# Two-layer per-batch adapter matmul with residuals: five hand-synchronised engine programs, interleaved batches, split float32r products

A Trainium2 kernel in raw Bass, reviewed for correctness before it was run.

## The reference

~~~python
import numpy as np
import jax
import jax.numpy as jnp
def _softmax(x, axis=-1):
    return jax.nn.softmax(x, axis=axis)
def _gelu(x):
    return jax.nn.gelu(x, approximate=True)
def _silu(x):
    return jax.nn.silu(x)
def _sigmoid(x):
    return jax.nn.sigmoid(x)
def _layernorm(x, axis=-1, eps=1e-05):
    m = jnp.mean(x, axis=axis, keepdims=True)
    v = jnp.var(x, axis=axis, keepdims=True)
    return (x - m) / jnp.sqrt(v + eps)
def _scatter_add(tgt, idx, src, axis=0):
    return tgt.at[idx].add(src)
def _segment_sum(src, seg, n):
    return jax.ops.segment_sum(src, seg, n)
kernel_name = 'mk_cond_resid_d2_seqx_r4_fa9c6d'
def setup_inputs(seed: int=0):
    np.random.seed(seed)
    _w = jnp.asarray
    def _rec_inputs():
        import jax
        import jax.numpy as jnp
        _rk = jax.random.key(seed)
        x = -7.109e-05 + 0.9999 * jax.random.normal(jax.random.fold_in(_rk, 1), (8, 256, 1024), jnp.float32)
        _lenS = 256 - jax.random.randint(jax.random.fold_in(_rk, 7), (8,), 0, max(1, 256 // 4) + 1, jnp.int32)
        _lenS2 = 256 - jax.random.randint(jax.random.fold_in(_rk, 8), (8,), 0, max(1, 256 // 4) + 1, jnp.int32)
        itok_B_1_14 = jax.random.randint(jax.random.fold_in(_rk, 11), (8,), 1, 15, jnp.int32)
        itok_B_3_7 = jax.random.randint(jax.random.fold_in(_rk, 12), (8,), 3, 8, jnp.int32)
        return (x, itok_B_1_14, itok_B_3_7)
    x, itok_B_1_14, itok_B_3_7 = _rec_inputs()
    def _L0_cond_setup():
        import jax, jax.numpy as jnp
        import numpy as np
        B, S, D_IN = (8, 512, 1024)
        A, D_OUT = (16, 1024)
        key = jax.random.key(seed)
        k1, k2, k3 = jax.random.split(key, 3)
        x = jax.random.normal(k1, (B, S, D_IN), dtype=jnp.float32)
        weight = jax.random.normal(k2, (A, D_OUT, D_IN), dtype=jnp.float32) * 0.02
        adapter_ids = jax.random.randint(k3, (B,), 0, A, dtype=jnp.int64)
        return {'x': x, 'weight': weight, 'adapter_ids': adapter_ids}
    _L0_cond_all = _L0_cond_setup()
    _L0_cond_in = {k: v for k, v in _L0_cond_all.items() if k in ('weight',)}
    del _L0_cond_all
    def _L1_cond_setup():
        import jax, jax.numpy as jnp
        import numpy as np
        MAX_LORAS, OUT, IN = (8, 1024, 1024)
        B, S = (4, 512)
        key = jax.random.key(seed)
        k1, k2, k3 = jax.random.split(key, 3)
        x = jax.random.normal(k1, (B, S, IN), dtype=jnp.float32)
        weight = jax.random.normal(k2, (MAX_LORAS, OUT, IN), dtype=jnp.float32) * 0.02
        adapter_ids = jax.random.randint(k3, (B,), 0, MAX_LORAS, dtype=jnp.int32)
        return {'x': x, 'weight': weight, 'adapter_ids': adapter_ids}
    _L1_cond_all = _L1_cond_setup()
    _L1_cond_in = {k: v for k, v in _L1_cond_all.items() if k in ('weight',)}
    del _L1_cond_all
    return {'x': x, 'itok_B_1_14': itok_B_1_14, 'itok_B_3_7': itok_B_3_7, 'L0_cond_weight': _L0_cond_in['weight'], 'L1_cond_weight': _L1_cond_in['weight']}
def reference(x, itok_B_1_14, itok_B_3_7, L0_cond_weight, L1_cond_weight):
    import jax
    import jax.numpy as jnp
    def _L0_cond_ref(x, weight, adapter_ids):
        import jax, jax.numpy as jnp
        import numpy as np
        B, S, D_IN = (8, 512, 1024)
        A, D_OUT = (16, 1024)
        w = weight[adapter_ids]
        return jnp.einsum('bij,bkj->bik', x, w)
    def _L1_cond_ref(x, weight, adapter_ids):
        import jax, jax.numpy as jnp
        import numpy as np
        MAX_LORAS, OUT, IN = (8, 1024, 1024)
        B, S = (4, 512)
        w = weight[adapter_ids]
        return jnp.einsum('bsi,boi->bso', x, w)
    x = x + _L0_cond_ref(x, L0_cond_weight, itok_B_1_14)
    x = x + _L1_cond_ref(x, L1_cond_weight, itok_B_3_7)
    return x
_drawn_inputs = setup_inputs
def setup_inputs(seed=0):
    import zlib
    import numpy as np
    out = dict(_drawn_inputs(seed))
    spreads = {}
    factors = {}
    for name, (base, spread) in spreads.items():
        noise = np.random.default_rng([zlib.crc32(name.encode()), seed]).standard_normal(out[name].shape)
        drawn = base * np.exp(spread * noise) if base else spread * noise
        out[name] = jnp.asarray(drawn.astype(out[name].dtype))
    for name, factor in factors.items():
        out[name] = (out[name] * factor).astype(out[name].dtype)
    return out
~~~

## The kernel

A first version; none has passed the check yet.

The kernel computes `x + x·W0[id0]ᵀ` and then the same with `W1[id1]` for eight batches, as sixteen stages in which one batch's first layer alternates with an earlier batch's second layer. Weights arrive in 32-row blocks and VectorE transposes them. ScalarE and GpSimd split them into float32r high and low parts, and TensorE accumulates three products per tile to keep near-fp32 accuracy. Rings, double buffers and running semaphore counts let all five engines overlap across stage boundaries, and the two output halves are stored separately as they finish.

~~~python
from contextlib import ExitStack
import concourse.bass as bass
from concourse import mybir
from concourse.alu_op_type import AluOpType as ALU
F32 = mybir.dt.float32
F32R = mybir.dt.float32r
P = 128
QUADRANTS = 4
BLOCK = P // QUADRANTS
BANK = 512
RING = 4
LEAD = 3
def residual_adapters(nc, x, ids0, ids1, weights0, weights1, out):
    B, S, D = x.shape
    A0, A1 = weights0.shape[0], weights1.shape[0]
    ROWS = S // P
    TILES = D // P
    HALVES = D // BANK
    PAIRS = TILES // 2
    UNITS = HALVES * PAIRS
    WIDE = D // QUADRANTS
    LAST = 2 * B - 1
    ADDS = HALVES * ROWS
    COPIES = ROWS
    W_DMA = 16 * QUADRANTS
    assert ROWS == 2 and HALVES == 2 and PAIRS == RING and TILES * BLOCK == WIDE
    with ExitStack() as ctx:
        def sb(name, shape, dtype):
            return ctx.enter_context(nc.sbuf_tensor(name, shape, dtype))
        def sem(name):
            return ctx.enter_context(nc.semaphore(name))
        raw = [[sb(f"raw{s}{h}", [P, BANK // BLOCK, WIDE], F32) for h in range(HALVES)] for s in range(2)]
        turned = sb("turned", [P, RING, 2, BANK], F32)
        w_hi = sb("w_hi", [P, RING, 2, BANK], F32R)
        w_lo = sb("w_lo", [P, RING, 2, BANK], F32R)
        x_rows = sb("x_rows", [P, ROWS, D], F32)
        mid_rows = sb("mid_rows", [P, ROWS, D], F32)
        rows = [sb(f"rows{s}", [P, ROWS, D], F32) for s in range(2)]
        out_rows = sb("out_rows", [P, ROWS, D], F32)
        a_hi = [sb(f"a_hi{s}", [P, TILES, S], F32R) for s in range(2)]
        a_lo = [sb(f"a_lo{s}", [P, TILES, S], F32R) for s in range(2)]
        ident = sb("ident", [P, P], F32)
        acc = [[ctx.enter_context(nc.psum_tensor(f"acc{h}{i}", [P, BANK], F32)) for i in range(ROWS)]
               for h in range(HALVES)]
        turn = [ctx.enter_context(nc.psum_tensor(f"turn{g}", [P, 2, S], F32)) for g in range(PAIRS)]
        raw_landed = [[sem(f"raw_landed{s}{h}") for h in range(HALVES)] for s in range(2)]
        start_landed = sem("start_landed")
        x_landed = sem("x_landed")
        x1_landed = sem("x1_landed")
        zeroed = sem("zeroed")
        ident_ready = sem("ident_ready")
        w_turned = sem("w_turned")
        w_hi_ready = sem("w_hi_ready")
        w_lo_ready = sem("w_lo_ready")
        a_turned = sem("a_turned")
        a_hi_ready = sem("a_hi_ready")
        a_lo_ready = sem("a_lo_ready")
        rows_ready = sem("rows_ready")
        multiplied = sem("multiplied")
        added = sem("added")
        stored = [sem(f"stored{h}") for h in range(HALVES)]
        block = ctx.enter_context(nc.Block())
        @block.sync
        def _(sp):
            def load_weights(weights, adapter, parity, h, first=0, last=WIDE, landed=None):
                for q in range(QUADRANTS):
                    sp.dma_start(
                        raw[parity][h][BLOCK * q:BLOCK * (q + 1), :, first:last],
                        weights[adapter, BANK * h:BANK * (h + 1), WIDE * q + first:WIDE * q + last]
                        .rearrange("(b k) j -> k b j", k=BLOCK),
                    ).then_inc(landed or raw_landed[parity][h], 16)
            def adapter_of(ids, b, count):
                return sp.value_load(ids[0:1, bass.ds(b, 1)], min_val=0, max_val=count - 1)
            def next_weights(stage, parity, weights, adapter, h):
                sp.wait_ge(w_turned, UNITS * stage + PAIRS * (h + 1))
                load_weights(weights, adapter, parity, h)
            def store(b, stage, h):
                sp.wait_ge(added, ADDS * stage + ROWS * (h + 1))
                sp.dma_start(out[b, :, BANK * h:BANK * (h + 1)].rearrange("(i p) k -> p i k", p=P),
                             out_rows[:, :, BANK * h:BANK * (h + 1)]).then_inc(stored[h], 16)
            adapter = adapter_of(ids0, 0, A0)
            load_weights(weights0, adapter, 0, 0, 0, WIDE // 2, start_landed)
            load_weights(weights0, adapter, 0, 0, WIDE // 2, WIDE)
            load_weights(weights0, adapter, 0, 1)
            sp.dma_start(mid_rows[:, :, :], x[1].rearrange("(i p) j -> p i j", p=P)).then_inc(x1_landed, 16)
            adapter = adapter_of(ids0, 1, A0)
            load_weights(weights0, adapter, 1, 0)
            load_weights(weights0, adapter, 1, 1)
            adapter = adapter_of(ids1, 0, A1)
            next_weights(0, 0, weights1, adapter, 0)
            next_weights(0, 0, weights1, adapter, 1)
            with sp.Fori(0, B - 2) as b:
                sp.wait_ge(rows_ready, COPIES * (2 * b + 2))
                sp.dma_start(x_rows[:, :, :], x[b + 2].rearrange("(i p) j -> p i j", p=P)).then_inc(x_landed, 16)
                adapter = adapter_of(ids0, b + 2, A0)
                next_weights(2 * b + 1, 1, weights0, adapter, 0)
                next_weights(2 * b + 1, 1, weights0, adapter, 1)
                adapter = adapter_of(ids1, b + 1, A1)
                next_weights(2 * b + 2, 0, weights1, adapter, 0)
                store(b, 2 * b + 2, 0)
                next_weights(2 * b + 2, 0, weights1, adapter, 1)
                store(b, 2 * b + 2, 1)
            adapter = adapter_of(ids1, B - 1, A1)
            next_weights(LAST - 2, 1, weights1, adapter, 0)
            next_weights(LAST - 2, 1, weights1, adapter, 1)
            for h in range(HALVES):
                store(B - 2, LAST - 1, h)
            for h in range(HALVES):
                store(B - 1, LAST, h)
            for h in range(HALVES):
                sp.wait_ge(stored[h], 16 * B)
        @block.vector
        def _(dve):
            def turn_weights(stage, parity, u):
                h, pair = u // PAIRS, u % PAIRS
                if isinstance(stage, int) and stage == 0:
                    if u == 0:
                        dve.wait_ge(start_landed, W_DMA)
                    if u in (PAIRS // 2, PAIRS):
                        dve.wait_ge(raw_landed[0][h], W_DMA)
                elif pair == 0:
                    dve.wait_ge(raw_landed[parity][h], (stage + 2 - parity) * (W_DMA // 2))
                if not (isinstance(stage, int) and stage == 0 and u < RING):
                    dve.wait_ge(w_lo_ready, UNITS * stage + u + 1 - RING)
                nc.vector.transpose(
                    turned[:, u % RING, :, :].rearrange("p t (b k) -> p t b k", k=BLOCK),
                    raw[parity][h][:, :, 2 * BLOCK * pair:2 * BLOCK * (pair + 1)]
                    .rearrange("p b (t r) -> p t b r", t=2),
                ).then_inc(w_turned, 1)
            def row_remainders(stage, parity, g):
                dve.wait_ge(a_hi_ready, PAIRS * stage + g + 1)
                nc.vector.tensor_tensor(a_lo[parity][:, 2 * g:2 * g + 2, :], turn[g][:, :, :],
                                        a_hi[parity][:, 2 * g:2 * g + 2, :].bitcast(F32),
                                        ALU.subtract).then_inc(a_lo_ready, 1)
            def add_rows(stage, parity, h, result):
                dve.wait_ge(multiplied, UNITS * stage + PAIRS * (h + 1))
                for i in range(ROWS):
                    quads = slice(QUADRANTS // HALVES * h, QUADRANTS // HALVES * (h + 1))
                    nc.vector.tensor_tensor(
                        result[:, i, :].rearrange("p (q t r) -> p q t r", q=QUADRANTS, r=BLOCK)[:, quads],
                        acc[h][i][:, :].rearrange("p (q t r) -> p q t r", t=TILES, r=BLOCK),
                        rows[parity][:, i, :].rearrange("p (t q r) -> p q t r", q=QUADRANTS, r=BLOCK)[:, quads],
                        ALU.add).then_inc(added, 1)
            def run_stage(stage, parity, result, before, batch=None, last=False):
                for u in range(UNITS):
                    v = (u + LEAD) % UNITS
                    if u + LEAD < UNITS:
                        turn_weights(stage, parity, v)
                    elif not last:
                        turn_weights(stage + 1, 1 - parity, v)
                    if u == 0 and before is not None:
                        if before is out_rows:
                            dve.wait_ge(stored[1], 16 * batch)
                        add_rows(stage - 1, 1 - parity, 1, before)
                    if u == PAIRS:
                        if result is out_rows:
                            dve.wait_ge(stored[0], 16 * batch)
                        else:
                            dve.wait_ge(rows_ready, COPIES * (stage + 2))
                        add_rows(stage, parity, 0, result)
                    if 1 <= u <= PAIRS and not last:
                        row_remainders(stage + 1, 1 - parity, u - 1)
            for u in range(LEAD):
                turn_weights(0, 0, u)
            for g in range(PAIRS):
                row_remainders(0, 0, g)
            run_stage(0, 0, mid_rows, None)
            run_stage(1, 1, mid_rows, mid_rows)
            run_stage(2, 0, out_rows, mid_rows, batch=0)
            with dve.Fori(1, B - 1) as b:
                run_stage(2 * b + 1, 1, mid_rows, out_rows, batch=b - 1)
                run_stage(2 * b + 2, 0, out_rows, mid_rows, batch=b)
            run_stage(LAST, 1, out_rows, out_rows, batch=B - 1, last=True)
            add_rows(LAST, 1, 1, out_rows)
        @block.scalar
        def _(act):
            def round_weights(stage, u):
                if not (isinstance(stage, int) and stage == 0 and u < RING):
                    act.wait_ge(multiplied, UNITS * stage + u + 1 - RING)
                act.wait_ge(w_turned, UNITS * stage + u + 1)
                nc.scalar.copy(w_hi[:, u % RING, :, :], turned[:, u % RING, :, :]).then_inc(w_hi_ready, 1)
            def round_rows(stage, parity, g):
                act.wait_ge(a_turned, PAIRS * stage + g + 1)
                nc.scalar.copy(a_hi[parity][:, 2 * g:2 * g + 2, :], turn[g][:, :, :]).then_inc(a_hi_ready, 1)
            def bring_rows(parity, source, i):
                nc.scalar.copy(rows[parity][:, i, :].rearrange("p (t q r) -> p t q r", q=QUADRANTS, r=BLOCK),
                               source[:, i, :].rearrange("p (q t r) -> p t q r", q=QUADRANTS, r=BLOCK)
                               ).then_inc(rows_ready, 1)
            def run_stage(stage, parity, source, landed, last=False):
                for u in range(UNITS):
                    if u + LEAD < UNITS:
                        round_weights(stage, u + LEAD)
                    elif not last:
                        round_weights(stage + 1, u + LEAD - UNITS)
                    if u == 0 and not last:
                        if landed:
                            act.wait_ge(*landed)
                        if not (isinstance(stage, int) and stage == 0):
                            act.wait_ge(added, ADDS * stage)
                    if u < ROWS and not last:
                        bring_rows(1 - parity, source, u)
                    if 1 <= u <= PAIRS and not last:
                        round_rows(stage + 1, 1 - parity, u - 1)
            act.dma_start(x_rows[:, :, :], x[0].rearrange("(i p) j -> p i j", p=P)).then_inc(x_landed, 16)
            act.wait_ge(x_landed, 16)
            for i in range(ROWS):
                bring_rows(0, x_rows, i)
            for g in range(PAIRS):
                round_rows(0, 0, g)
            for u in range(LEAD):
                round_weights(0, u)
            run_stage(0, 0, mid_rows, (x1_landed, 16))
            with act.Fori(0, B - 2) as b:
                run_stage(2 * b + 1, 1, mid_rows, None)
                run_stage(2 * b + 2, 0, x_rows, (x_landed, 16 * (b + 2)))
            run_stage(LAST - 2, 1, mid_rows, None)
            run_stage(LAST - 1, 0, mid_rows, None)
            run_stage(LAST, 1, None, None, last=True)
        @block.gpsimd
        def _(pool):
            nc.gpsimd.memset(ident[:, :], 0.0).then_inc(zeroed, 1)
            pool.wait_ge(zeroed, 1)
            nc.gpsimd.affine_select(out=ident[:, :], in_=ident[:, :], compare_op=ALU.not_equal, fill=1.0, base=0,
                                    pattern=[[-1, P]], channel_multiplier=1).then_inc(ident_ready, 1)
            with pool.Fori(0, (LAST + 1) * UNITS // RING) as turn_of_ring:
                for slot in range(RING):
                    pool.wait_ge(w_hi_ready, RING * turn_of_ring + slot + 1)
                    nc.gpsimd.tensor_tensor(w_lo[:, slot, :, :], turned[:, slot, :, :],
                                            w_hi[:, slot, :, :].bitcast(F32), ALU.subtract).then_inc(w_lo_ready, 1)
        @block.tensor
        def _(pe):
            def turn_rows(parity, g):
                for t in (2 * g, 2 * g + 1):
                    for i in range(ROWS):
                        done = pe.transpose(turn[g][:, t % 2, P * i:P * (i + 1)], rows[parity][:, i, P * t:P * (t + 1)],
                                            ident[:, :])
                done.then_inc(a_turned, 1)
            def multiply(stage, parity, u):
                h, pair = u // PAIRS, u % PAIRS
                if h == 0:
                    pe.wait_ge(a_lo_ready, PAIRS * stage + pair + 1)
                if pair == 0 and not (isinstance(stage, int) and stage == 0):
                    pe.wait_ge(added, ADDS * (stage - 1) + ROWS * (h + 1))
                pe.wait_ge(w_lo_ready, UNITS * stage + u + 1)
                for t in range(2):
                    for i in range(ROWS):
                        mine = slice(P * i, P * (i + 1))
                        tile = 2 * pair + t
                        hi, lo = a_hi[parity][:, tile, mine], a_lo[parity][:, tile, mine]
                        first, last = tile == 0, tile == TILES - 1
                        pe.matmul(acc[h][i][:, :], hi, w_hi[:, u % RING, t, :], start=first, stop=False)
                        pe.matmul(acc[h][i][:, :], hi, w_lo[:, u % RING, t, :], start=False, stop=False)
                        done = pe.matmul(acc[h][i][:, :], lo, w_hi[:, u % RING, t, :], start=False, stop=last)
                done.then_inc(multiplied, 1)
            def run_stage(stage, parity, last=False):
                for u in range(UNITS):
                    multiply(stage, parity, u)
                    if 1 <= u <= PAIRS and not last:
                        if u == 1:
                            pe.wait_ge(rows_ready, COPIES * (stage + 2))
                        turn_rows(1 - parity, u - 1)
            pe.wait_ge(ident_ready, 1)
            pe.wait_ge(rows_ready, COPIES)
            for g in range(PAIRS):
                turn_rows(0, g)
            run_stage(0, 0)
            with pe.Fori(0, B - 2) as b:
                run_stage(2 * b + 1, 1)
                run_stage(2 * b + 2, 0)
            run_stage(LAST - 2, 1)
            run_stage(LAST - 1, 0)
            run_stage(LAST, 1, last=True)
def kernel(x, itok_B_1_14, itok_B_3_7, L0_cond_weight, L1_cond_weight):
    import numpy as np
    import concourse.bacc as bacc
    from concourse.bass_utils import run_bass_kernel_spmd
    nc = bacc.Bacc("TRN2", target_bir_lowering=False, num_devices=1)
    arrays = {
        "x": np.ascontiguousarray(x),
        "ids0": np.ascontiguousarray(itok_B_1_14).reshape(1, -1),
        "ids1": np.ascontiguousarray(itok_B_3_7).reshape(1, -1),
        "weights0": np.ascontiguousarray(L0_cond_weight),
        "weights1": np.ascontiguousarray(L1_cond_weight),
    }
    ins = [nc.dram_tensor(n, a.shape, mybir.dt.from_np(a.dtype), kind="ExternalInput").ap()
           for n, a in arrays.items()]
    out = nc.dram_tensor("out", arrays["x"].shape, F32, kind="ExternalOutput").ap()
    residual_adapters(nc, *ins, out)
    return run_bass_kernel_spmd(nc, [arrays], core_ids=[0]).results[0]["out"]
~~~

## The check

The check is the build for the chip, then a run in the instruction-level simulator with its race detector on. The run must end, and the outputs must be finite and agree with the reference within bounds. The ways it can end:

A. it passes
B. a data race: two accesses to the same memory (SBUF, PSUM or DRAM) that nothing orders, a PSUM bank conflict among them
C. a semaphore race: a wait that different increments can meet, or an increment or clear that is not ordered with a wait and can change what the wait sees
D. deadlock or hang: instructions wait on each other for ever, whether the build finds the cycle, the simulator stops, or the run times out
E. NaN or inf turns up in an output or on the way
F. wrong values: finite, but they differ from the reference by more than the check allows
G. a read of memory that was never written or still holds another tile's data, or an access out of bounds
H. the build refuses the kernel: no space, an operand or instruction that the hardware rules do not allow, or a check of the builder such as low-precision accumulation
I. the chip stops the program with an error

## The review, before the run

**Layout.** `raw` partition 32q+k holds row 512h+32b+k, columns 256q+j. After the 32×32 block transposes, tile `2*pair+t` carries input 256q+32·tile+r on partition 32q+r. `bring_rows` permutes x the same way, and `add_rows` undoes it. This is safe.

**Space.** SBUF use is about 184.5 KiB per partition. PSUM holds four `acc` and four `turn` tensors of 2 KiB each, which fills all eight banks.

**Weight ring.**
- `turned` is rewritten after `w_lo_ready >= n-3`, which follows both the ScalarE and GpSimd reads.
- `w_hi` waits for `multiplied >= n-3`. `w_lo` inherits that wait through `w_hi_ready`.

These are safe.

**Raw weights.** Each load adds 64. Stage 2 waits for (2+2)·32 = 128 and stage 3 for (3+1)·32 = 128. The split first load uses `start_landed` for columns 0–127 and `raw_landed[0][0]` for the rest. Reloads wait for `w_turned`. This is safe.

**PSUM.**
- `acc[h]` restarts only after `added >= 4(stage-1)+2(h+1)`.
- Each accumulation group has its own bank, so the bank-wide clear of written bits described in the Trainium skill's PSUM page harms no neighbour.
- `turn[g]` is rewritten after the `a_lo_ready` wait in `multiply`. ScalarE and VectorE reads of it are ordered by `a_hi_ready`.

**Rows.**
- `rows` is overwritten after `added >= 4*stage`.
- `mid_rows` is overwritten after `rows_ready >= 2(stage+2)`.
- `x_rows` is reloaded after `rows_ready >= 2(2b+2)`.

These are safe.

**Output rows: the least trusted place.** VectorE's `run_stage` uses one `batch` argument for two waits:
- At `u == 0`, `dve.wait_ge(stored[1], 16 * batch)` protects the second half of the *previous* stage's result.
- At `u == PAIRS`, `dve.wait_ge(stored[0], 16 * batch)` protects the first half of *this* stage's result.

Inside the loop each call uses only one of them:
- Stage 2b+1 passes `batch=b-1` with `before=out_rows`. Batch b-1 is pending, so b-1 earlier stores are required. This is correct.
- Stage 2b+2 passes `batch=b` with `result=out_rows`, so b earlier stores are required. This is correct.

The final call, `run_stage(LAST, 1, out_rows, out_rows, batch=B - 1, last=True)`, uses both waits with `batch` = 7. At `u == 0` VectorE waits for `stored[1] >= 112`, then would run `add_rows(14, 0, 1, out_rows)`, the second half of batch 6.

SP's loop runs b = 0..5, so `stored[1]` has reached 6·16 = 96. The seventh increment comes from `store(B - 2, LAST - 1, 1)`, which waits for `added >= 4·14 + 2·2 = 60`.

At that moment `added` is 56 for stages 0–13 plus 2 for stage 14's first half, which is 58. The missing two increments come from the `add_rows` behind VectorE's wait. VectorE waits on SP and SP waits on VectorE. The correct threshold there is 96.

Nothing else increments either semaphore. TensorE also stops, at its second-half `added >= 60` wait in stage 15.

A second flaw hides behind this one. The closing `add_rows(LAST, 1, 1, out_rows)` has no wait of its own for batch 6's second-half store (`stored[1] >= 112`). If only the threshold were lowered to 96, that write could overlap the DMA still reading `out_rows`. It is not reached in this version.

**Rest of liveness.** Stages 0–14 advance. SP's order of loads and stores always has its producers ahead of it, and VectorE's stored waits there are satisfiable.

**Numerics and initialisation.** High and low parts with three products recover nearly fp32 accuracy. Each group's first matmul uses `start=True`, and the identity is filled under `zeroed`.

**Build risk.** `value_load` from a DRAM access pattern, register-valued waits, the 4-D VectorE transpose and float32r outputs on three engines could be refused. None is clearly forbidden.

Chances: A 3%, B 4%, C 2%, D 78%, E 1%, F 2%, G 1%, H 8%, I 1%.

Forecast: D

## The result

The version deadlocked.

~~~text
DeadlockException: Deadlock detected!
simulate(): machine quiescent with 7 timeline(s) still parked — deadlock:
  core 0 I-1049: parked on SemWait { wait: SyncWait { sync_type: semaphore, id: 109, ant_name: Some("w_turned"), wait_mode: sem_ge_imm, wait_value: Some(125), wait_reg: None }, receive_overhead_ns: 8 }
  core 0 I-1051: parked on DeviceAcquire { device: Engine { engine: Activation, component: WAIT_STAGE }, role: OTHER, parts: DeviceParts { mask: 65535, mode: 0 } }
  core 0 I-1076: parked on SemWait { wait: SyncWait { sync_type: semaphore, id: 110, ant_name: Some("w_hi_ready"), wait_mode: sem_ge_reg, wait_value: None, wait_reg: Some("Pool_tmp_1073") }, receive_overhead_ns: 35 }
  core 0 I-1078: parked on DeviceAcquire { device: Engine { engine: Pool, component: WAIT_STAGE }, role: OTHER, parts: DeviceParts { mask: 65535, mode: 0 } }
  core 0 I-1885: parked on SemWait { wait: SyncWait { sync_type: semaphore, id: 117, ant_name: Some("added"), wait_mode: sem_ge_imm, wait_value: Some(60), wait_reg: None }, receive_overhead_ns: 12 }
  core 0 I-457: parked on SemWait { wait: SyncWait { sync_type: semaphore, id: 117, ant_name: Some("added"), wait_mode: sem_ge_imm, wait_value: Some(60), wait_reg: None }, receive_overhead_ns: 0 }
  core 0 I-733: parked on SemWait { wait: SyncWait { sync_type: semaphore, id: 119, ant_name: Some("stored1"), wait_mode: sem_ge_imm, wait_value: Some(112), wait_reg: None }, receive_overhead_ns: 11 }
  Core 0: DVE waits for SP, SP waits for DVE.
  The program has branches, so an instruction said to be still to come may never run.
  Core 0: DVE is stuck at I-733 (EventSemaphore, just before kernel.py:139): stored1 (Sem119) is 96 and must be >= 112. SP I-457 (DMACopy, kernel.py:79) would add 16, but SP is stuck at it; 1 more instruction would add to it.
  Core 0: SP is stuck at I-457 (DMACopy, kernel.py:79): added (Sem117) is 58 and must be >= 60. DVE I-734 (TensorTensor, kernel.py:139) would add 1, but comes 1 instruction after I-733, where DVE is stuck; 5 more instructions would add to it.
  Core 0: PL is stuck at I-1076 (TensorTensor, kernel.py:228): w_hi_ready (Sem110) is 124 and must be >= 125. ACT I-1049 (TensorCopy, kernel.py:181) would add 1, but ACT is stuck at it; 3 more instructions would add to it.
  Core 0: ACT is stuck at I-1049 (TensorCopy, kernel.py:181): w_turned (Sem109) is 124 and must be >= 125. DVE I-738 (StreamTranspose, kernel.py:125) would add 1, but comes 4 instructions after I-733, where DVE is stuck; 3 more instructions would add to it.
[cut]
~~~

## The repair

A later version passed the same check. Against the failing version:

~~~diff
--- before.py
+++ after.py
@@ -132,7 +132,9 @@
                 nc.vector.tensor_tensor(a_lo[parity][:, 2 * g:2 * g + 2, :], turn[g][:, :, :],
                                         a_hi[parity][:, 2 * g:2 * g + 2, :].bitcast(F32),
                                         ALU.subtract).then_inc(a_lo_ready, 1)
-            def add_rows(stage, parity, h, result):
+            def add_rows(stage, parity, h, result, batch):
+                if result is out_rows and not (isinstance(batch, int) and batch == 0):
+                    dve.wait_ge(stored[h], 16 * batch)
                 dve.wait_ge(multiplied, UNITS * stage + PAIRS * (h + 1))
                 for i in range(ROWS):
                     quads = slice(QUADRANTS // HALVES * h, QUADRANTS // HALVES * (h + 1))
@@ -141,37 +143,33 @@
                         acc[h][i][:, :].rearrange("p (q t r) -> p q t r", t=TILES, r=BLOCK),
                         rows[parity][:, i, :].rearrange("p (t q r) -> p q t r", q=QUADRANTS, r=BLOCK)[:, quads],
                         ALU.add).then_inc(added, 1)
-            def run_stage(stage, parity, result, before, batch=None, last=False):
+            def run_stage(stage, parity, result, before, last=False):
                 for u in range(UNITS):
                     v = (u + LEAD) % UNITS
                     if u + LEAD < UNITS:
                         turn_weights(stage, parity, v)
                     elif not last:
                         turn_weights(stage + 1, 1 - parity, v)
-                    if u == 0 and before is not None:
-                        if before is out_rows:
-                            dve.wait_ge(stored[1], 16 * batch)
-                        add_rows(stage - 1, 1 - parity, 1, before)
+                    if u == 0 and before:
+                        add_rows(stage - 1, 1 - parity, 1, *before)
                     if u == PAIRS:
-                        if result is out_rows:
-                            dve.wait_ge(stored[0], 16 * batch)
-                        else:
+                        if result[0] is mid_rows:
                             dve.wait_ge(rows_ready, COPIES * (stage + 2))
-                        add_rows(stage, parity, 0, result)
+                        add_rows(stage, parity, 0, *result)
                     if 1 <= u <= PAIRS and not last:
                         row_remainders(stage + 1, 1 - parity, u - 1)
             for u in range(LEAD):
                 turn_weights(0, 0, u)
             for g in range(PAIRS):
                 row_remainders(0, 0, g)
-            run_stage(0, 0, mid_rows, None)
-            run_stage(1, 1, mid_rows, mid_rows)
-            run_stage(2, 0, out_rows, mid_rows, batch=0)
+            run_stage(0, 0, (mid_rows, 0), None)
+            run_stage(1, 1, (mid_rows, 1), (mid_rows, 0))
+            run_stage(2, 0, (out_rows, 0), (mid_rows, 1))
             with dve.Fori(1, B - 1) as b:
-                run_stage(2 * b + 1, 1, mid_rows, out_rows, batch=b - 1)
-                run_stage(2 * b + 2, 0, out_rows, mid_rows, batch=b)
-            run_stage(LAST, 1, out_rows, out_rows, batch=B - 1, last=True)
-            add_rows(LAST, 1, 1, out_rows)
+                run_stage(2 * b + 1, 1, (mid_rows, b + 1), (out_rows, b - 1))
+                run_stage(2 * b + 2, 0, (out_rows, b), (mid_rows, b + 1))
+            run_stage(LAST, 1, (out_rows, B - 1), (out_rows, B - 2), last=True)
+            add_rows(LAST, 1, 1, out_rows, B - 1)
         @block.scalar
         def _(act):
             def round_weights(stage, u):
~~~

## Which parts matter

Each of these was run through the same check:

- the repair without its part at lines 144 to 144 (from `def run_stage(stage, parity, result, before, batch=None, last=False):`) of the failing version: passed the check

## Why

`run_stage` on VectorE has one `batch` parameter but uses it for two waits about different batches. At `u == 0`, `dve.wait_ge(stored[1], 16 * batch)` precedes the second half of the previous stage (`before`). At `u == PAIRS`, `dve.wait_ge(stored[0], 16 * batch)` precedes the first half of the current stage (`result`). Each call inside the loop takes only one of these waits, so one number is enough. The closing call `run_stage(LAST, 1, out_rows, out_rows, batch=B - 1, last=True)` takes both, and 7 is right only for the second.

**Code order on VectorE.** In stage 15 at `u == 0`, the wait `stored[1] >= 16 * 7 = 112` follows the transpose of weight unit 3. Behind it come `add_rows(14, 0, 1, out_rows)`, which gives two increments of `added`, and later the transpose of weight unit 4.

**Code order on SP.** The loop runs b = 0 to 5, so `stored[1]` reaches 6 · 16 = 96. After the loop, `store(B - 2, LAST - 1, 1)` first waits for `added >= 4·14 + 2·2 = 60`, and only then issues the DMA that would bring `stored[1]` to 112.

`added` is 14 · 4 = 56 for stages 0–13 plus 2 for the first half of stage 14, which makes 58. The missing two increments sit behind VectorE's wait, and the missing 16 sit behind SP's. This is the tool's "stored1 (Sem119) is 96 and must be >= 112" against "added (Sem117) is 58 and must be >= 60".

The other parked engines follow from this pair:
- Before the wait, VectorE turned 15 · 8 + 4 = 124 weight units. ScalarE's `round_weights(15, 4)` needs `w_turned` at 125.
- GpSimd then lacks the 125th `w_hi_ready`.
- The I-1885 wait for `added` at 60 matches TensorE's `multiply(15, 1, 4)`.
- The two `WAIT_STAGE` entries are on Activation and Pool, the engines of the two waits above.

**The repair.** Each result now travels with its own batch: `run_stage(LAST, 1, (out_rows, B - 1), (out_rows, B - 2), last=True)`. The store wait moves into `add_rows` as `dve.wait_ge(stored[h], 16 * batch)`. The second half of batch 6 therefore waits for 6 · 16 = 96, which has arrived. `added` reaches 60, SP issues the store, and the cycle is gone. This cures the fault. The wait that remains still protects `out_rows` from the store of batch 5.

The same move gives the closing `add_rows(LAST, 1, 1, out_rows, B - 1)` a wait for `stored[1] >= 112`. The failing version has no such wait at that place. With the threshold merely lowered to 96, nothing in the code would keep that write off `out_rows` while batch 6's second-half store still reads it. That smaller change was not run, so no run shows a race report for it.

**Lines with nothing to do with it.** Line 144 only drops the `batch=None` parameter from the signature, and the repair passed without that part. By the code, the batch numbers paired with `mid_rows` never reach a wait. The literal-zero test only skips a wait for 0, and `if result[0] is mid_rows` keeps the old `rows_ready` wait.

## On a chip

It would hang on a chip too: the code makes VectorE and SP each wait for an increment that only the other can release. The Trainium skill, "Debugging Trainium Hangs", lists unsatisfiable semaphore waits as a cause of kernel hangs, which end in an execution timeout; no chip run is shown.

## The review in hindsight

The forecast was right, and the cause was the one the tool reported. The deciding step was to ask, for the `run_stage` calls in VectorE's loop and for the final one, which of the two `stored` waits each takes. The review found that the final call "uses both waits with `batch` = 7". It then put numbers on both sides: `stored[1]` at 96 against 112, `added` at 58 against 60. Both pairs appear in the tool's message, as does the wait for `added >= 60` that the review gave to TensorE.

The review also named the missing wait before the closing `add_rows`, and the repair adds one there. That this would show as a race once the threshold is 96 stays not run.

The build risks it listed did not come about: this version was built and simulated, and the repaired one, which leaves those constructs alone, passed.

## What to carry to other kernels

When one helper parameter feeds two waits, list for every call which waits are taken and work out the threshold of each. Look hardest at the peeled first and last calls, where both can be active. For each threshold, check that the increments it needs can be issued before the work that stands behind the wait. Keeping the count together with the buffer it protects, as the repair does, lets each write of that buffer have its own threshold, which still has to be checked.
